# A change to a kernel

A Trainium2 kernel in raw Bass. Each change is traced through the code before it is run; then its result is given, and at the end why.

## The inputs

The reference program's inputs, by name, type and shape:

~~~text
x: float32 [100000, 96]
src: int32 [50000]
dst: int32 [50000]
edge_attr_32: float32 [50000, 32]
edge_attr_96: float32 [50000, 96]
L0_gnn_mW1: float32 [128, 96]
L0_gnn_mb1: float32 [96]
L0_gnn_mW2: float32 [96, 96]
L0_gnn_mb2: float32 [96]
L0_gnn_gW1: float32 [128, 96]
L0_gnn_gb1: float32 [96]
L0_gnn_gW2: float32 [96, 1]
L0_gnn_gb2: float32 [1]
L0_gnn_uW1: float32 [192, 96]
L0_gnn_ub1: float32 [96]
L0_gnn_uW2: float32 [96, 96]
L0_gnn_ub2: float32 [96]
L0_gnn_ln_g: float32 [96]
L0_gnn_ln_b: float32 [96]
L1_gnn_Wm1: float32 [192, 96]
L1_gnn_bm1: float32 [96]
L1_gnn_Wm2: float32 [96, 96]
L1_gnn_bm2: float32 [96]
L1_gnn_Wu1: float32 [192, 96]
L1_gnn_bu1: float32 [96]
L1_gnn_Wu2: float32 [96, 96]
L1_gnn_bu2: float32 [96]
L2_gnn_W: float32 [96, 96]
L2_gnn_b: float32 [96]
L3_gnn_W0: float32 [96, 96]
L3_gnn_b0: float32 [96]
L3_gnn_W1: float32 [96, 96]
L3_gnn_b1: float32 [96]
L3_gnn_W2: float32 [96, 96]
L3_gnn_b2: float32 [96]
~~~

## The kernel

This version passes the check below. Parts that the changes do not touch are left out, as marked.

~~~python
from contextlib import ExitStack
import concourse.bass as bass
from concourse import mybir
F32 = mybir.dt.float32
F16 = mybir.dt.float16
I32 = mybir.dt.int32
ALU = mybir.AluOpType
ACT = mybir.ActivationFunctionType
P = 128
D = 96
DA = 32
N = 100000
E = 50000
G = 4
GE = G * P
EG = 98
ET = EG * G
E_PAD = EG * GE
# ... lines 19 to 21 left out
HI, LO = 98, 1024
# ... lines 23 to 33 left out
    def __init__(self, sem, base=0):
        self.sem, self.base = sem, base
def need(eng, count, value):
    sem, base = (count.sem, count.base) if isinstance(count, Count) else (count, 0)
    if not isinstance(value, int) or value > 0:
        eng.wait_ge(sem, value + base)
class Group:
# ... lines 41 to 43 left out
    def shift(self, by):
        return Group(self.turn, self.c + by)
    def at(self, slots):
        return self.c % slots
    def use(self, slots):
        return self.c // slots if self.turn is None else self.turn * (UNROLL // slots) + self.c // slots
def landed(g, slots, dmas=1):
    return 16 * dmas * (g.use(slots) + 1)
def freed(g, slots, dmas=1):
    return 16 * dmas * g.use(slots)
def ended(n, slots, s, dmas=1):
# ... lines 55 to 57 left out
def pipelined(eng, n, stages):
    most = max(stage[1] for stage in stages)
    last = max([n + most] + [stage[2] for stage in stages if len(stage) > 2])
    first = (most + 2 * UNROLL - 1) // UNROLL * UNROLL
    turns = (n - 1 - first) // UNROLL
    def step(g):
        for stage, lag, *always in stages:
            if g.turn is not None or (always and g.c < always[0]) or (not always and 0 <= g.c - lag < n):
                stage(g.shift(-lag))
    for i in range(first):
        step(Group(None, i))
    with eng.Fori(0, turns) as turn:
        for c in range(UNROLL):
            step(Group(turn, first + c))
    for i in range(first + turns * UNROLL, last):
        step(Group(None, i))
def build(nc, a, out):
    with ExitStack() as ctx:
        def sb(name, shape, dt=F32):
            return ctx.enter_context(nc.sbuf_tensor(name, shape, dt))
        def sem(name):
            return ctx.enter_context(nc.semaphore(name))
        def dram(name, shape, dt=F32):
# ... lines 81 to 86 stand in the diff
        c1 = dram("c1", (E_PAD + 1, D))
        c2 = dram("c2", (E_PAD + 1, D))
        ident = sb("ident", [P, P])
        before = sb("before", [HI, HI])
# ... lines 91 to 93 left out
        home_i = sb("home_i", [HI, LO], I32)
        mw1 = sb("mw1", [D + DA, D])
# ... lines 96 to 101 stand in the diff
        wm2 = sb("wm2", [D + 1, D])
        wu1 = sb("wu1", [D, 2, D])
# ... lines 104 to 106 left out
        bias = sb("bias", [D, 5])
        rows = sb("rows", [P, 5, D])
# ... lines 109 to 114 stand in the diff
        src_at = sb("src_at", [P, ET])
        dst_at = sb("dst_at", [P, ET])
# ... lines 117 to 136 left out
        idx = sb("idx", [P, 6, 2, G], I32)
        idx_out = sb("idx_out", [P, 3, G], I32)
        got = sb("got", [P, 3, 2, GI, 2])
        xs = sb("xs", [P, 6, G, D])
        xd = sb("xd", [P, 6, G, D])
# ... lines 142 to 147 left out
        var = sb("var", [P, 3 * G])
# ... lines 149 to 152 left out
        res = sb("res", [P, 2, 3 * G])
        root1 = sb("root1", [P, 3 * G])
        rstd = sb("rstd", [P, 3, 3, G])
        nmr = sb("nmr", [P, 3, 3, G])
        scaled = sb("scaled", [P, 3, 2, G])
# ... lines 158 to 160 left out
        m1 = sb("m1", [D + 1, 2, GE])
        g1 = sb("g1", [D + 1, 2, GE])
        u1 = sb("u1", [D + 1, 2, GE])
        v1 = g1
# ... lines 165 to 175 stand in the diff
        yg = sb("yg", [P, 2, G, D])
        yx = sb("yx", [P, G, D])
        xb = sb("xb", [P, 3, G, D])
        dego = xb[0:HI, :, :, :].rearrange("p s c d -> p (s c d)")[:, 0:LO]
        xn = sb("xn", [P, 6, G, D])
        blk = xn[0:LB, 0:4, :, :].rearrange("p s c d -> p (s c d)").rearrange("p (k b e) -> p k b e", k=3, b=4)
        xo = sb("xo", [P, 3, G, D])
        oo = sb("oo", [P, 3, G, D])
        bank = [ctx.enter_context(nc.psum_tensor(f"bank{i}", [P, 512], F32)) for i in range(8)]
        def tok(b, w=D):
            return b[:, 0:G * w].rearrange("p (a c) -> p a c", c=w)
# ... lines 187 to 203 left out
        sp_turn = sem("sp_turn")
        nd_made = sem("nd_made")
# ... lines 206 to 211 stand in the diff
            made = {}
            for name in counts:
                made[name] = Count(sem(f"{tag}_{name}")) if after is None else \
                    Count(after[name].sem, after[name].base + after["n"] * after["counts"][name])
            for name, (many, dmas) in slots.items():
                made[name] = []
                for s in range(many):
                    if after is None:
                        made[name].append(Count(sem(f"{tag}_{name}{s}")))
                        continue
                    extra = 16 if name == "attr" and s == (EG - 1) % many else 0
                    last = after[name][s]
                    base = last.base + ended(after["n"], many, s, after["slots"][name][1]) + extra
                    made[name].append(Count(last.sem, base))
            for name in own:
                made[name] = Count(sem(f"{tag}_{name}"))
            return dict(made, n=n, counts=counts, slots=slots)
# ... lines 229 to 249 stand in the diff
            return g.turn is None and g.c == n - 1
        def node_view(t, first):
# ... lines 252 to 260 left out
        def _(sp):
            def load(dst, src):
                sp.dma_start(dst, src).then_inc(weights_in, 16)
# ... lines 264 to 266 left out
            for st, name in ((st_s, "src"), (st_d, "dst")):
                sp.dma_start(st[0:whole, :], a[name][0:whole * ET].rearrange("(p t) -> p t", t=ET)).then_inc(staged, 16)
                sp.dma_start(st[whole:whole + 1, 0:E - whole * ET],
                             a[name][whole * ET:E].rearrange("(p t) -> p t", p=1)).then_inc(staged, 16)
            sp.wait_ge(staged, 64)
            sp.dma_start(srcp.rearrange("(p t) -> p t", t=ET), st_s[:]).then_inc(scratch_out, 16)
            sp.dma_start(dstp[1:1 + E_PAD].rearrange("(p t) -> p t", t=ET), st_d[:]).then_inc(scratch_out, 16)
# ... lines 274 to 279 stand in the diff
            load(gw1[:], a["L0_gnn_gW1"][:, :])
            for w, name, b in ((mw2, "L0_gnn_mW2", "L0_gnn_mb2"), (gw2, "L0_gnn_gW2", "L0_gnn_gb2"),
# ... lines 282 to 294 left out
            for k, name in enumerate(("L0_gnn_ln_g", "L0_gnn_ln_b", "L3_gnn_b0", "L3_gnn_b1", "L3_gnn_b2")):
                load(rows[:, k, :], a[name].partition_broadcast(P))
# ... lines 297 to 302 stand in the diff
                .then_inc(info_out, 16)
            def dense_load(g):
                need(sp, dn["upd"], 4 * (g.j - 5))
                sp.sem_inc(sp_turn, 1)
                need(sp, dn["xb"], g.j - 5)
                sp.sem_inc(sp_turn, 1)
                sp.dma_start(xd[:, g.at(6), :, :], node_view(a["x"], node_start(g.j))).then_inc(dn["x_in"][g.at(6)].sem, 16)
            def dense_store_x1(g):
                need(sp, dn["upd"], 4 * (g.j + 1))
                if is_last_group(g, NG):
                    before = g.shift(-1)
# ... lines 314 to 317 left out
            def dense_store_x2(g):
# ... lines 319 to 321 left out
                if is_last_group(g, NG):
                    before = g.shift(-1)
# ... lines 324 to 330 left out
            def edge_phase(ph, t, last, behind):
                attr = a["edge_attr_32"] if ph is e0 else a["edge_attr_96"]
                into = hs[:, :, :, D:D + DA] if ph is e0 else drop[:, :, :, :]
                def edge_load(g):
                    s = g.at(3)
                    if ph is e0:
                        need(sp, ph["tr"], g.j - 2)
                        sp.sem_inc(sp_turn, 1)
# ... lines 339 to 349 stand in the diff
                        rest = E - first - full * P
                        sp.dma_start(into[:, s, 0:full, :], attr[first:first + full * P, :]
                                     .rearrange("(c p) d -> p c d", p=P)).then_inc(ph["attr"][s].sem, 16)
# ... lines 353 to 369 stand in the diff
                    source = e1 if k == 0 else conv[0]
                    for s in range(3):
                        need(sp, source["x_out"][s], ended(EG, 3, s))
# ... lines 373 to 389 stand in the diff
                def conv_store(g):
                    need(sp, ph["upd"], 2 * (g.j + 1))
                    sp.sem_inc(sp_turn, 1)
# ... lines 393 to 401 stand in the diff
                need(sp, conv[2]["x_out"][s], ended(EG, 3, s))
                need(sp, conv[3]["scattered"][s], ended(EG, 3, s, G))
# ... lines 404 to 406 left out
        def _(pool):
            nc.gpsimd.memset(ident[:], 0.0).then_inc(consts, 1)
            nc.gpsimd.memset(before[:], 0.0).then_inc(consts, 1)
# ... lines 410 to 440 left out
                    .then_inc(dn["xb"].sem, 1)
# ... lines 442 to 476 left out
                        .then_inc(ph["xb"].sem, 1)
# ... lines 478 to 513 left out
                                            neg_half[:, 0:1].broadcast_to([P, G]), ALU.pow).then_inc(ph["std"].sem, 1)
# ... lines 515 to 517 left out
        def _(act):
            def normed(into, x, b, q):
                for c in range(G):
                    ins = nc.scalar.activation(into[:, c, :], x[:, c, :], ACT.Relu, bias=nmr[:, b, q, c:c + 1],
                                               scale=rstd[:, b, q, c:c + 1])
                return ins
            def hot_rows(g):
                need(act, counted, g.j - 1)
                for which in range(2):
                    ins = nc.scalar.activation(apart[:, g.at(2), which, :], iota_hi[:], ACT.Square,
                                               bias=hi_of[:, which, bass.ds(g.j, 1)], scale=-1.0)
# ... lines 529 to 537 left out
                normed(hd[:, g.at(3), :, :], xd[:, g.at(6), :, :], g.at(3), 0).then_inc(dn["norm"].sem, 1)
# ... lines 539 to 542 left out
            def norm_y(g):
# ... lines 544 to 546 left out
                for c in range(G):
                    ins = nc.scalar.activation(yg[:, g.at(2), c, :], y[:, g.at(2), c, :], ACT.Identity,
                                               bias=nmr[:, b, 1, c:c + 1], scale=rstd[:, b, 1, c:c + 1])
# ... lines 550 to 554 left out
            def gelu1(g):
                need(act, dn["z1"], g.j + 1)
                need(act, dn["u1"], g.j - 1)
                nc.scalar.activation(u1[0:D, g.at(2), :], bank[1][0:D, :], ACT.Gelu, bias=bias[:, 2:3])\
                    .then_inc(dn["g1"].sem, 1)
            def evac2(g):
                need(act, dn["t2"], g.j + 1)
                need(act, dn["z2"], g.j - 1)
                nc.scalar.activation(hsT[0:D, g.at(2), :], bank[3][0:D, :], ACT.Copy).then_inc(dn["r2"].sem, 1)
            def relu2(g):
                need(act, dn["z2"], g.j + 1)
                need(act, dn["u2"], g.j - 1)
                nc.scalar.activation(v1[0:D, g.at(2), :], bank[4][0:D, :], ACT.Relu, bias=bias[:, 4:5])\
                    .then_inc(dn["g2"].sem, 1)
# ... lines 569 to 587 stand in the diff
                    b = g.shift(2).at(3)
                    need(act, ph["root"], ROOT * (g.j + 2 + 1))
# ... lines 590 to 593 left out
                    normed(hd[:, g.at(6), :, :], xd[:, g.at(6), :, :], b, 1).then_inc(ph["norm"].sem, 1)
                def evac(g):
# ... lines 596 to 599 left out
                    nc.scalar.activation(hdT[:, g.at(6), :], bank[1][0:D, :], ACT.Copy).then_inc(ph["trr"].sem, 1)
                def hidden(g):
                    need(act, ph["hid"], g.j + 1)
                    need(act, ph["tok"], g.j - 1)
                    if first:
                        nc.scalar.activation(m1[0:D, g.at(2), :], bank[2][0:D, :], ACT.Gelu, bias=bias[:, 0:1])
                        nc.scalar.activation(g1[0:D, g.at(2), :], bank[3][0:D, :], ACT.Gelu, bias=bias[:, 1:2])\
                            .then_inc(ph["act"].sem, 1)
# ... lines 608 to 634 stand in the diff
                def rows_in(g):
                    b = g.at(3)
                    need(act, ph["seg"], g.j - 1)
                    if k == 0:
                        need(act, ph["nmr"], g.j + 1)
                        normed(msg[:, g.at(2), :, 0:D], xs[:, g.at(6), :, :], b, 0).then_inc(ph["h"].sem, 1)
# ... lines 641 to 645 left out
                    for c in range(G):
                        if k == 1:
                            ins = nc.scalar.activation(msg[:, g.at(2), c, 0:D], xs[:, g.at(6), c, :], ACT.Relu,
                                                       bias=scaled[:, b, 1, c:c + 1], scale=scaled[:, b, 0, c:c + 1])
                        else:
                            ins = nc.scalar.activation(msg[:, g.at(2), c, 0:D], xs[:, g.at(6), c, :], ACT.Relu,
                                                       scale=now[:, g.at(6), 0, c:c + 1])
# ... lines 653 to 659 stand in the diff
            pe.wait_ge(consts, 7)
            for k in range(3):
# ... lines 662 to 681 left out
            def products(into, w, x, done):
                nc.tensor.matmul(into, w, x, start=True, stop=True).then_inc(done.sem, 1)
# ... lines 684 to 688 left out
                ins.then_inc(dn["t1"].sem, 1)
# ... lines 690 to 722 left out
            for ph in (e0, e1):
                first = ph is e0
                def tr(g):
# ... lines 726 to 734 left out
                    ins.then_inc(ph["tr"].sem, 1)
                def hid(g):
                    need(pe, ph["trr"], g.j + 1)
                    need(pe, ph["act"], g.j)
                    if first:
                        nc.tensor.matmul(bank[2][0:D, :], mw1[:], hsT[:, g.at(2), :], start=True, stop=True)
                        products(bank[3][0:D, :], gw1[:], hsT[:, g.at(2), :], ph["hid"])
                    else:
# ... lines 743 to 770 stand in the diff
                        .then_inc(ph["z"].sem, 1)
                def upd_u(g):
                    need(pe, ph["g"], g.j + 1)
                    need(pe, ph["upd"], 5 * (g.j - 1) + 1 if first else g.j)
                    for c in range(G):
                        ins = nc.tensor.matmul(tok(bank[7])[:, c, :], u1[:, g.at(2), c * P:(c + 1) * P],
# ... lines 777 to 804 stand in the diff
            nc.vector.memset(st_s[:], NO_NODE).then_inc(pad_set, 1)
            nc.vector.memset(st_d[:], NO_NODE).then_inc(pad_set, 1)
# ... lines 807 to 816 left out
            nc.vector.memset(aggT[:, 2, :], 0.0).then_inc(const_step, 1)
# ... lines 818 to 824 left out
            for k in range(3):
                dve.wait_ge(blk_t, k + 1)
                nc.vector.tensor_copy(cols[:, k, :], bank[0][:, 0:ET]).then_inc(col_step, 1)
# ... lines 828 to 833 stand in the diff
            nc.vector.tensor_scalar(out_at[:], cols[:, 1, :], -FAR, None, ALU.add)
            nc.vector.tensor_scalar(in_tab[:], cols[:, 1, :], 0.0, None, ALU.is_ge).then_inc(col_step, 1)
# ... lines 836 to 839 left out
            nc.vector.tensor_tensor(is_last[:], is_last[:], in_tab[:], ALU.mult).then_inc(col_step, 1)
# ... lines 841 to 844 left out
            nc.vector.tensor_tensor(out_at[:], out_at[:], is_last[:], ALU.mult).then_inc(col_step, 1)
# ... lines 846 to 874 left out
            def degree_roots(into, of, scratch, done):
                p, q, r, t = scratch
                v = nc.vector
                def then(ins, step):
                    ins.then_inc(done, 1)
                    dve.wait_ge(done, step)
# ... lines 881 to 889 left out
                then(v.scalar_tensor_tensor(out=into, in0=q, scalar=CUBE[2], in1=t, op0=ALU.add, op1=ALU.mult), 10)
            x_flat = [b[:, :, :, :].rearrange("p s c d -> p (s c d)") for b in (xs, xd, hd)]
# ... lines 892 to 897 stand in the diff
                    ins = nc.vector.bn_stats(stats[:, q, c, :], x[:, c, :])
                ins.then_inc(step.sem, 1)
                need(dve, step, at + 1)
                dve.sem_inc(dve_turn, 1)
# ... lines 902 to 905 left out
                dve.sem_inc(dve_turn, 1)
            def roots_of(ph, readers):
                def roots(g):
# ... lines 909 to 951 left out
            def update_y(step, g, hd_slot, u_bank, per, b, q):
                nc.vector.tensor_tensor(y[:, g.at(2), :, :], hd[:, hd_slot, :, :], tok(u_bank), ALU.add)\
                    .then_inc(step.sem, 1)
                need(dve, step, per * g.j + 1)
                moments(y[:, g.at(2), :, :], mv[:, b, q, :, :], q, step, per * g.j + 1)
            def update_x(ph, g, lag, per, q, into, shifted):
                b = g.shift(lag).at(3)
                need(dve, ph["root"], ROOT * (g.j + lag + 1))
                dve.sem_inc(dve_turn, 1)
                for c in range(G):
                    ins = nc.vector.scalar_tensor_tensor(out=yg[:, g.at(2), c, :], in0=y[:, g.at(2), c, :],
                                                         scalar=mv[:, b, q, c, 0:1], in1=rows[:, 0, :],
                                                         op0=ALU.subtract, op1=ALU.mult)
                ins.then_inc(ph["upd"].sem, 1)
                need(dve, ph["upd"], per * g.j + 4)
                for c in range(G):
                    ins = nc.vector.scalar_tensor_tensor(out=into[:, c, :], in0=yg[:, g.at(2), c, :],
                                                         scalar=rstd[:, b, q, c:c + 1], in1=shifted[:, c, :],
                                                         op0=ALU.mult, op1=ALU.add)
                ins.then_inc(ph["upd"].sem, 1)
# ... lines 972 to 985 left out
                    .then_inc(dn["upd"].sem, 1)
                need(dve, dn["upd"], 4 * g.j + 1)
                nc.vector.tensor_tensor(xn[:, g.at(6), :, :], yx[:], xb[:, g.at(3), :, :], ALU.add)\
                    .then_inc(dn["upd"].sem, 1)
# ... lines 990 to 1003 left out
                    .then_inc(dn["idx"].sem, 1)
# ... lines 1005 to 1011 left out
            def read_dense(g):
                done = ((dn["norm"], g.j - 2), (dn["norm_y"], g.j - 4), (dn["norm2"], g.j - 6))
# ... lines 1014 to 1024 left out
            nc.vector.tensor_scalar(in_tab[:], row_src[:], float(E_PAD), float(E_PAD + N), ALU.is_lt, ALU.mult)\
                .then_inc(idx_step, 1)
# ... lines 1027 to 1074 stand in the diff
                def take_idx(g):
                    s = g.at(6)
                    need(dve, ph["xs"][s], freed(g, 6, G))
                    need(dve, ph["xd"][s], freed(g, 6, G))
                    dve.sem_inc(dve_turn, 1)
                    nc.vector.tensor_copy(idx[:, s, 0, :], (src_at if first else row_src)[:, bass.ds(g.j * G, G)])
                    nc.vector.tensor_copy(idx[:, s, 1, :], (dst_at if first else row_dst)[:, bass.ds(g.j * G, G)])\
                        .then_inc(ph["idx"].sem, 1)
                def edge_moments(g):
# ... lines 1084 to 1086 left out
                    dve.sem_inc(dve_turn, 1)
# ... lines 1088 to 1090 left out
                    ins.then_inc(ph["mom"].sem, 1)
                    need(dve, ph["mom"], 2 * g.j + 1)
                    dve.sem_inc(dve_turn, 1)
                    for q in range(2):
                        for c in range(G):
# ... lines 1096 to 1101 stand in the diff
                    need(dve, ph["seg"], g.j - 1)
                    nc.vector.tensor_tensor(msg[:, g.at(2), :, 0:D], tok(bank[4], D + 1)[:, :, 0:D],
                                            drop[:, g.at(3), :, :], ALU.mult).then_inc(ph["msg"].sem, 1)
# ... lines 1105 to 1116 stand in the diff
                        .then_inc(ph["upd"].sem, 1)
                def read_rows(g):
                    return ((ph["norm"], g.j - 4 if g.turn is not None else min(g.j - 4, EG)),)
                if not first:
                    for s in range(3):
# ... lines 1122 to 1134 stand in the diff
            for k, ph in enumerate(conv):
                m = D + 1 if k == 0 else D
                where = (row_src, row_src3, row_srcc, row_srcc)[k]
                before_ph = e1 if k == 0 else conv[k - 1]
                for s in range(3):
# ... lines 1140 to 1147 stand in the diff
                    need(dve, ph["h"], g.j - 5)
                    need(dve, ph["upd"], 2 * (g.j - 5))
                    dve.sem_inc(dve_turn, 1)
# ... lines 1151 to 1153 left out
                    nc.vector.tensor_copy(idx[:, s, 0, :], where[:, bass.ds(g.j * G, G)]).then_inc(ph["idx"].sem, 1)
                def row_moments(g):
                    need(dve, ph["xs"][g.at(6)], landed(g, 6, G))
                    dve.sem_inc(dve_turn, 1)
# ... lines 1158 to 1161 left out
                        .then_inc(ph["var"].sem, 1)
# ... lines 1163 to 1169 left out
                        .then_inc(ph["nmr"].sem, 1)
# ... lines 1171 to 1175 left out
                        .then_inc(ph["scaled"].sem, 1)
                def finish(g):
# ... lines 1178 to 1189 left out
                        nc.vector.tensor_copy(deg[:, bass.ds(g.j * G, G)], u[:, :, D]).then_inc(ph["upd"].sem, 1)
# ... lines 1191 to 1195 left out
                        ins.then_inc(ph["upd"].sem, 1)
# ... lines 1197 to 1202 left out
                    if k < 3:
                        ins.then_inc(ph["upd"].sem, 2)
                        return
                    ins.then_inc(ph["upd"].sem, 1)
                    nc.vector.tensor_copy(idx_out[:, o, :], out_at[:, bass.ds(g.j * G, G)])
                    need(dve, ph["upd"], 2 * g.j + 1)
# ... lines 1209 to 1219 stand in the diff
_INS = ['x', 'src', 'dst', 'edge_attr_32', 'edge_attr_96',
        'L0_gnn_mW1', 'L0_gnn_mb1', 'L0_gnn_mW2', 'L0_gnn_mb2', 'L0_gnn_gW1', 'L0_gnn_gb1', 'L0_gnn_gW2',
# ... lines 1222 to 1241 left out
~~~

## The check

Each version is built for the chip and then run in the instruction-level simulator with its race detector on. The run must end, and the outputs must be finite and agree with the reference within bounds. A version can fail by a data race, a semaphore race, a deadlock, NaN or inf, wrong values, a read of memory that it has not written, or a refusal by the build. The simulator fills memory that was never written with NaN and refuses most reads of bytes that still belong to an earlier tile.

## Change 1, to the kernel above

~~~diff
--- before.py
+++ after.py
@@ -81,6 +81,7 @@
             return nc.dram_tensor(name, shape, dt, kind="Internal").ap()
         srcp = dram("srcp", (E_PAD,), I32)
         dstp = dram("dstp", (E_PAD + 2,), I32)
+        goes_d = dram("goes_d", (E_PAD,))
         info_d = dram("info_d", (HI * LO, 2))
         t1 = dram("t1", (E_PAD + N, D))
         t2 = dram("t2", (E_PAD + N + E_PAD, D))
@@ -96,6 +97,7 @@
         gw1 = sb("gw1", [D + DA, D])
         mw2 = sb("mw2", [D + 1, D])
         gw2 = sb("gw2", [D + 1, 1])
+        gw2_wide = sb("gw2_wide", [D + 1, D])
         uw1 = sb("uw1", [D, 2, D])
         uw2 = sb("uw2", [D + 1, D])
         wm1 = sb("wm1", [D, 2, D])
@@ -109,6 +111,8 @@
         relu_b2 = sb("relu_b2", [P, D])
         st_s = sb("st_s", [P, ET], I32)
         st_d = sb("st_d", [P, ET], I32)
+        st_p = sb("st_p", [P, ET], I32)
+        st_goes = sb("st_goes", [P, ET])
         edge_pad = sb("edge_pad", [1, 2], I32)
         blk_i = sb("blk_i", [LB, 3, 4, P], I32)
         cols = sb("cols", [P, 3, ET])
@@ -165,11 +169,10 @@
         gate = sb("gate", [P, 2, 2, G])
         now = sb("now", [P, 6, 2, G])
         msg = sb("msg", [P, 2, G, D + 1])
-        same = sb("same", [P, 3, G, P])
-        iota_lo_i = same[:, 0:2, :, :].rearrange("p s c e -> p (s c e)").bitcast(I32)
-        goes_on = sb("goes_on", [P, 3, G, P])
-        minus_prev = sb("minus_prev", [P, 3, G])
-        dst_row = sb("dst_row", [P, 3, GE + 1], I32)
+        goes = sb("goes", [P, 3, GE])
+        iota_lo_i = goes[:, 0:2, :].rearrange("p s e -> p (s e)").bitcast(I32)
+        tanh_g = sb("tanh_g", [D, 2, GE])
+        msgT = sb("msgT", [D, 2, GE])
         drop = sb("drop", [P, 3, G, D])
         aggT = sb("aggT", [D + 1, 3, GE])
         y = sb("y", [P, 2, G, D])
@@ -206,6 +209,9 @@
         ns_made = sem("ns_made")
         dve_turn = sem("dve_turn")
         rows_ready = sem("rows_ready")
+        prev_in = sem("prev_in")
+        goes_made = sem("goes_made")
+        goes_out = sem("goes_out")
         idx_step = sem("idx_step")
         n_weights = [0]
         def Phase(tag, n, counts, slots, own=(), after=None):
@@ -229,21 +235,19 @@
         dn = Phase("dense", NG, dict(norm=1, mom=2, t1=1, r1=1, z1=1, g1=1, u1=1, upd=4, yu=3, t2=1, r2=1, z2=1, g2=1,
                                      u2=1, fin=1, norm2=1, norm_y=1, xb=1, oo=1, idx=1, kept=1),
                    dict(x_in=(6, 1), x1_out=(6, 1), x2_out=(3, 1), o_out=(3, 1), got=(3, 2 * GI)), ["root"])
-        e0 = Phase("edge", EG, dict(idx=1, mom=2, norm=1, same=2, on=2, tr=1, trr=1, hid=1, act=1, tok=1, msg=3, seg=1,
-                                    agg=G, z=1, g=1, u=1, upd=5, xb=1),
-                   dict(xs=(6, G), xd=(6, G), attr=(3, 1), dst=(3, 1), x_out=(3, 1)), ["root0"])
-        e1 = Phase("edge", EG, dict(e0["counts"], on=0, msg=1, upd=1, xb=0), e0["slots"], ["root1"], after=e0)
-        e0["by_act"], e1["by_act"] = True, False
+        e0 = Phase("edge", EG, dict(idx=1, mom=2, norm=1, tr=1, trr=1, hid=1, act=1, tok=1, gate=1, msg=1, seg=0,
+                                    agg=1, z=1, g=1, u=1, upd=5, xb=1),
+                   dict(xs=(6, G), xd=(6, G), attr=(3, 1), goes=(3, 1), x_out=(3, 1)), ["root0"])
+        e1 = Phase("edge", EG, dict(e0["counts"], gate=0, seg=1, upd=1, xb=0), e0["slots"], ["root1"], after=e0)
         e0["root"], e1["root"] = e0["root0"], e1["root1"]
         conv = []
         for k in range(4):
             conv.append(Phase(
-                "conv", EG, dict(idx=1, mom=2 if k < 2 else 0, var=k < 2, std=k < 2, nmr=k < 2, scaled=1 if k == 1 else 0, same=2, on=2 * (k < 2), h=1, seg=1,
-                                 agg=G, u=1, upd=2),
-                dict(xs=(6, G), dst=(3, 1), res=(6, 1 if k in (0, 3) else 0), x_out=(3, 1 if k < 3 else 0),
+                "conv", EG, dict(idx=1, mom=2 if k < 2 else 0, var=k < 2, std=k < 2, nmr=k < 2, scaled=1 if k == 1 else 0, h=1, seg=1,
+                                 agg=1, u=1, upd=2),
+                dict(xs=(6, G), goes=(3, 1), res=(6, 1 if k in (0, 3) else 0), x_out=(3, 1 if k < 3 else 0),
                      scattered=(3, G if k == 3 else 0)),
                 after=conv[k - 1] if k else None))
-            conv[k]["by_act"] = k < 2
         def node_start(j):
             return min(j * GE, N - GE) if isinstance(j, int) else j * GE
         def is_last_group(g, n):
@@ -274,6 +278,7 @@
             sp.dma_start(dstp[0:1].rearrange("(p t) -> p t", p=1), edge_pad[:, 0:1]).then_inc(scratch_out, 16)
             sp.dma_start(dstp[E_PAD + 1:E_PAD + 2].rearrange("(p t) -> p t", p=1), edge_pad[:, 1:2]).then_inc(scratch_out, 16)
             sp.wait_ge(scratch_out, 64)
+            sp.dma_start(st_p[:], dstp[0:E_PAD].rearrange("(p t) -> p t", t=ET)).then_inc(prev_in, 16)
             for k, flat in enumerate((srcp, dstp[1:1 + E_PAD], dstp[2:2 + E_PAD])):
                 sp.dma_start(blk_i[:, k, :, :], flat.rearrange("(b t p) -> t b p", t=LB, p=P)).then_inc(blocks_in, 16)
             load(mw1[:], a["L0_gnn_mW1"][:, :])
@@ -297,6 +302,8 @@
             sp.wait_ge(weights_in, 16 * n_weights[0])
             for c, k in ((c1, 2), (c2, 3)):
                 sp.dma_start(c[E_PAD:E_PAD + 1, :], rows[0:1, k, :]).then_inc(rows_ready, 16)
+            sp.wait_ge(goes_made, 1)
+            sp.dma_start(goes_d.rearrange("(p t) -> p t", t=ET), st_goes[:]).then_inc(goes_out, 16)
             sp.wait_ge(table_step, 7)
             sp.wait_ge(ns_made, 10)
             sp.dma_start(info_d.rearrange("(h l) c -> h (l c)", l=LO), info[:].rearrange("h l c -> h (l c)"))\
@@ -339,11 +346,8 @@
                     else:
                         need(sp, ph["msg"], g.j - 2)
                         sp.sem_inc(sp_turn, 1)
-                    need(sp, ph["same"], 2 * (g.j - 2))
+                    need(sp, ph["agg"], g.j - 2)
                     sp.sem_inc(sp_turn, 1)
-                    if ph["by_act"]:
-                        need(sp, ph["on"], 2 * (g.j - 2))
-                        sp.sem_inc(sp_turn, 1)
                     first = g.j * GE
                     if is_last_group(g, EG):
                         full = (E - first) // P
@@ -353,17 +357,16 @@
                         sp.dma_start(into[0:rest, s, full, :], attr[E - rest:E, :]).then_inc(ph["attr"][s].sem, 16)
                     else:
                         sp.dma_start(into[:, s, :, :], edge_view(attr, first)).then_inc(ph["attr"][s].sem, 16)
-                    sp.dma_start(dst_row[:, s, :], dstp[bass.ds(first, GE + 1)].partition_broadcast(P))\
-                        .then_inc(ph["dst"][s].sem, 16)
+                    sp.dma_start(goes[0:D, s, :], goes_d[bass.ds(first, GE)].partition_broadcast(D))\
+                        .then_inc(ph["goes"][s].sem, 16)
                 def edge_store(g):
                     need(sp, ph["upd"], last * (g.j + 1))
                     sp.sem_inc(sp_turn, 1)
                     sp.dma_start(edge_view(t, g.j * GE), xo[:, g.at(3), :, :]).then_inc(ph["x_out"][g.at(3)].sem, 16)
                 pipelined(sp, EG, [(edge_load, 1), (edge_store, behind)])
             need(sp, dn["t2"], NG)
-            edge_phase(e0, t1, 5, 9)
-            need(sp, e0["on"], 2 * EG)
-            sp.sem_inc(sp_turn, 1)
+            sp.wait_ge(goes_out, 16)
+            edge_phase(e0, t1, 5, 8)
             edge_phase(e1, t2, 1, 7)
             for k, ph in enumerate(conv):
                 if k in (0, 3):
@@ -373,17 +376,14 @@
                 if k == 0:
                     need(sp, e1["upd"], EG)
                 def conv_load(g):
-                    need(sp, ph["same"], 2 * (g.j - 2))
+                    need(sp, ph["agg"], g.j - 2)
                     sp.sem_inc(sp_turn, 1)
-                    if ph["by_act"]:
-                        need(sp, ph["on"], 2 * (g.j - 2))
-                        sp.sem_inc(sp_turn, 1)
                     if k in (0, 3):
                         sp.sem_inc(sp_turn, 1)
                         need(sp, ph["upd"], 2 * (g.j - 5))
                     sp.sem_inc(sp_turn, 1)
-                    sp.dma_start(dst_row[:, g.at(3), :], dstp[bass.ds(g.j * GE, GE + 1)].partition_broadcast(P))\
-                        .then_inc(ph["dst"][g.at(3)].sem, 16)
+                    sp.dma_start(goes[:, g.at(3), :], goes_d[bass.ds(g.j * GE, GE)].partition_broadcast(P))\
+                        .then_inc(ph["goes"][g.at(3)].sem, 16)
                     if k in (0, 3):
                         first = g.j * GE + (E_PAD + N if k == 3 else 0)
                         sp.dma_start(xd[:, g.at(6), :, :], edge_view(t2, first)).then_inc(ph["res"][g.at(6)].sem, 16)
@@ -393,9 +393,7 @@
                     t, first = ((t2, E_PAD + N), (c1, 0), (c2, 0))[k]
                     sp.dma_start(edge_view(t, g.j * GE + first), xo[:, g.at(3), :, :])\
                         .then_inc(ph["x_out"][g.at(3)].sem, 16)
-                need(sp, e1["same"] if k == 0 else conv[k - 1]["same"], 2 * EG)
-                if k in (1, 2):
-                    need(sp, conv[k - 1]["on"], 2 * EG)
+                need(sp, e1["agg"] if k == 0 else conv[k - 1]["agg"], EG)
                 pipelined(sp, EG, [(conv_load, 1)] + ([(conv_store, 7)] if k < 3 else []))
             for s in range(3):
                 need(sp, conv[1]["x_out"][s], ended(EG, 3, s))
@@ -569,19 +567,6 @@
             act.wait_ge(const_step, 1)
             act.wait_ge(weights_in, 16 * n_weights[0])
             pipelined(act, NG, [(gelu1, 1), (relu2, 5), (norm1, 0), (norm2, 4), (evac1, 0), (norm_y, 2), (evac2, 4)])
-            def goes_on_of(ph):
-                def carries(g):
-                    s = g.at(3)
-                    need(act, ph["same"], 2 * (g.j + 1))
-                    need(act, ph["agg"], G * (g.j - 2))
-                    for c in range(G):
-                        ins = nc.scalar.activation(goes_on[:, s, c, :], dst_row[:, s, 1 + c * P:1 + (c + 1) * P],
-                                                   ACT.Square, bias=minus_prev[:, s, c:c + 1])
-                    ins.then_inc(ph["on"].sem, 1)
-                    need(act, ph["on"], 2 * g.j + 1)
-                    nc.scalar.activation(goes_on[:, s, :, :], goes_on[:, s, :, :], ACT.Relu, bias=1.0, scale=-1.0)\
-                        .then_inc(ph["on"].sem, 1)
-                return carries
             for ph in (e0, e1):
                 first = ph is e0
                 def norms(g):
@@ -608,27 +593,18 @@
                     else:
                         nc.scalar.activation(m1[0:D, g.at(2), :], bank[2][0:D, :], ACT.Relu, bias=bias[:, 3:4])\
                             .then_inc(ph["act"].sem, 1)
-                def message(g):
-                    mg = tok(bank[4], D + 1)
+                def half_gate(g):
                     need(act, ph["tok"], g.j + 1)
-                    nc.scalar.activation(gate[:, g.at(2), 0, :], mg[:, :, D], ACT.Tanh, scale=0.5)\
-                        .then_inc(ph["msg"].sem, 1)
-                    need(act, ph["msg"], 3 * g.j + 1)
-                    nc.scalar.activation(gate[:, g.at(2), 1, :], gate[:, g.at(2), 0, :], ACT.Copy, scale=0.5, bias=0.5)\
-                        .then_inc(ph["msg"].sem, 1)
-                    need(act, ph["seg"], g.j - 1)
-                    need(act, ph["msg"], 3 * g.j + 2)
-                    for c in range(G):
-                        ins = nc.scalar.activation(msg[:, g.at(2), c, 0:D], mg[:, c, 0:D], ACT.Copy,
-                                                   scale=gate[:, g.at(2), 1, c:c + 1])
-                    ins.then_inc(ph["msg"].sem, 1)
+                    need(act, ph["msg"], g.j - 1)
+                    nc.scalar.activation(tanh_g[:, g.at(2), :], bank[5][0:D, :], ACT.Tanh, scale=0.5)\
+                        .then_inc(ph["gate"].sem, 1)
                 def update_act(g):
                     need(act, ph["z"], g.j + 1)
                     need(act, ph["u"], g.j - 1)
                     nc.scalar.activation(u1[0:D, g.at(2), :], bank[6][0:D, :], ACT.Gelu if first else ACT.Relu,
                                          bias=bias[:, 2:3] if first else bias[:, 4:5]).then_inc(ph["g"].sem, 1)
                 if first:
-                    pipelined(act, EG, [(norms, 2), (message, 4), (update_act, 6), (hidden, 3), (evac, 2), (goes_on_of(ph), 3)])
+                    pipelined(act, EG, [(half_gate, 4), (update_act, 5), (norms, 2), (hidden, 3), (evac, 2)])
                 else:
                     pipelined(act, EG, [(norms, 2), (evac, 2), (update_act, 5), (hidden, 2)])
             for k, ph in enumerate(conv):
@@ -653,7 +629,7 @@
                     ins.then_inc(ph["h"].sem, 1)
                 if k >= 2:
                     need(act, ph["idx"], 1)
-                pipelined(act, EG, [(rows_in, 3), (goes_on_of(ph), 2)] if k < 2 else [(rows_in, 3)])
+                pipelined(act, EG, [(rows_in, 3)])
         @block.tensor
         def _(pe):
             pe.wait_ge(weights_in, 16 * n_weights[0])
@@ -743,28 +719,26 @@
                         nc.tensor.matmul(bank[2][0:D, :], wm1[:, 0, :], hsT[0:D, g.at(2), :], start=True, stop=False)
                         nc.tensor.matmul(bank[2][0:D, :], wm1[:, 1, :], hdT[:, g.at(6), :], start=False, stop=True)\
                             .then_inc(ph["hid"].sem, 1)
-                def tokens(g):
+                def messages(g):
                     need(pe, ph["act"], g.j + 1)
-                    need(pe, ph["msg"], 3 * g.j if first else g.j)
-                    mg = tok(bank[4], D + 1)
-                    for c in range(G):
-                        ins = nc.tensor.matmul(mg[:, c, 0:D], m1[:, g.at(2), c * P:(c + 1) * P],
-                                               (mw2 if first else wm2)[:], start=True, stop=True)
-                        if first:
-                            ins = nc.tensor.matmul(mg[:, c, D:D + 1], g1[:, g.at(2), c * P:(c + 1) * P], gw2[:],
-                                                   start=True, stop=True)
+                    need(pe, ph["msg"], g.j)
+                    if first:
+                        nc.tensor.matmul(bank[5][0:D, :], gw2_wide[:], g1[:, g.at(2), :], start=True, stop=True)
+                        products(bank[4][0:D, :], mw2[:], m1[:, g.at(2), :], ph["tok"])
+                        return
+                    for c in range(G):
+                        ins = nc.tensor.matmul(tok(bank[4])[:, c, :], m1[:, g.at(2), c * P:(c + 1) * P], wm2[:],
+                                               start=True, stop=True)
                     ins.then_inc(ph["tok"].sem, 1)
-                def seg(g):
-                    need(pe, ph["msg"], 3 * (g.j + 1) if first else g.j + 1)
-                    need(pe, ph["same"], 2 * (g.j + 1))
-                    need(pe, ph["agg"], G * g.j)
-                    for c in range(G):
-                        ins = nc.tensor.matmul(bank[5][0:D, c * P:(c + 1) * P], msg[:, g.at(2), c, 0:D],
-                                               same[:, g.at(3), c, :], start=True, stop=True)
+                def turn_messages(g):
+                    need(pe, ph["msg"], g.j + 1)
+                    need(pe, ph["agg"], g.j)
+                    for c in range(G):
+                        ins = nc.tensor.transpose(bank[5][0:D, c * P:(c + 1) * P], msg[:, g.at(2), c, 0:D], ident[:])
                     ins.then_inc(ph["seg"].sem, 1)
                 def upd_z(g):
                     w = uw1 if first else wu1
-                    need(pe, ph["agg"], G * (g.j + 1))
+                    need(pe, ph["agg"], g.j + 1)
                     need(pe, ph["g"], g.j)
                     nc.tensor.matmul(bank[6][0:D, :], w[:, 0, :], hdT[:, g.at(6), :], start=True, stop=False)
                     nc.tensor.matmul(bank[6][0:D, :], w[:, 1, :], aggT[0:D, g.at(3), :], start=False, stop=True)\
@@ -777,28 +751,26 @@
                                                (uw2 if first else wu2)[:], start=True, stop=True)
                     ins.then_inc(ph["u"].sem, 1)
                 if first:
-                    pipelined(pe, EG, [(seg, 5), (tokens, 4), (upd_u, 7), (upd_z, 6), (hid, 3), (tr, 2)])
+                    pipelined(pe, EG, [(messages, 4), (upd_u, 6), (upd_z, 5), (hid, 3), (tr, 2)])
                 else:
-                    pipelined(pe, EG, [(seg, 4), (tokens, 3), (tr, 2), (upd_z, 5), (hid, 2), (upd_u, 5)])
+                    pipelined(pe, EG, [(turn_messages, 4), (messages, 3), (tr, 2), (upd_z, 5), (hid, 2), (upd_u, 5)])
                 need(pe, ph["upd"], (5 if first else 1) * EG)
             for k, ph in enumerate(conv):
                 m = D + 1 if k == 0 else D
-                def seg(g):
+                def turn_rows(g):
                     need(pe, ph["h"], g.j + 1)
-                    need(pe, ph["same"], 2 * (g.j + 1))
-                    need(pe, ph["agg"], G * (g.j - 1))
-                    for c in range(G):
-                        ins = nc.tensor.matmul(bank[g.at(2)][0:m, c * P:(c + 1) * P], msg[:, g.at(2), c, 0:m],
-                                               same[:, g.at(3), c, :], start=True, stop=True)
+                    need(pe, ph["agg"], g.j - 1)
+                    for c in range(G):
+                        ins = nc.tensor.transpose(bank[g.at(2)][0:m, c * P:(c + 1) * P], msg[:, g.at(2), c, 0:m], ident[:])
                     ins.then_inc(ph["seg"].sem, 1)
                 def apply_w(g):
-                    need(pe, ph["agg"], G * (g.j + 1))
+                    need(pe, ph["agg"], g.j + 1)
                     need(pe, ph["upd"], 2 * (g.j - 1))
                     for c in range(G):
                         ins = nc.tensor.matmul(tok(bank[2 + g.at(2)], m)[:, c, :], aggT[0:m, g.at(3), c * P:(c + 1) * P],
                                                w2[:] if k == 0 else w3[:, k - 1, :], start=True, stop=True)
                     ins.then_inc(ph["u"].sem, 1)
-                pipelined(pe, EG, [(seg, 4), (apply_w, 5)])
+                pipelined(pe, EG, [(turn_rows, 4), (apply_w, 5)])
                 need(pe, ph["upd"], 2 * EG)
         @block.vector
         def _(dve):
@@ -828,6 +800,9 @@
             dve.wait_ge(col_step, 3)
             nc.vector.tensor_scalar(src_at[:], cols[:, 0, :], 0.0, None, ALU.max)
             nc.vector.tensor_scalar(dst_at[:], cols[:, 1, :], 0.0, None, ALU.max)
+            dve.wait_ge(prev_in, 16)
+            nc.vector.tensor_tensor(st_goes[:], st_d[:], st_p[:], ALU.is_equal).then_inc(goes_made, 1)
+            dve.wait_ge(goes_made, 1)
             nc.vector.tensor_copy(st_s[:], cols[:, 0, :])
             nc.vector.tensor_copy(st_d[:], cols[:, 1, :])
             nc.vector.tensor_tensor(is_last[:], cols[:, 1, :], cols[:, 2, :], ALU.not_equal)
@@ -892,6 +867,8 @@
             degree_roots(info[:, :, 1], dego,
                          [b[0:HI, i * LO:(i + 1) * LO] for b in x_flat[0:2] for i in range(2)], ns_made)
             dve.wait_ge(weights_in, 16 * n_weights[0])
+            nc.vector.tensor_scalar(uw1[:, 1, :], uw1[:, 1, :], 0.5, None, ALU.mult)
+            nc.vector.tensor_copy(gw2_wide[:], gw2[:, 0:1].broadcast_to([D + 1, D]))
             nc.vector.tensor_scalar(relu_b2[:], rows[:, 4, :], 0.0, None, ALU.max).then_inc(idx_step, 1)
             def moments(x, into, q, step, at):
                 for c in range(G):
@@ -1027,48 +1004,17 @@
             dve.wait_ge(idx_step, 2)
             nc.vector.tensor_tensor(row_src3[:], row_src[:], in_tab[:], ALU.add).then_inc(idx_step, 1)
             dve.wait_ge(idx_step, 3)
-            def match_of(ph):
-                def match(g):
-                    s = g.at(3)
-                    need(dve, ph["dst"][s], landed(g, 3))
-                    need(dve, ph["seg"], g.j - 2)
-                    need(dve, ph["agg"], G * (g.j - 2))
+            def sums_of(ph, source, made, m, done):
+                def sums(g):
+                    s, before = g.at(3), (g.at(3) + 2) % 3
+                    need(dve, made, g.j + 1)
+                    need(dve, ph["goes"][s], landed(g, 3))
+                    need(dve, done, g.j - 2)
                     dve.sem_inc(dve_turn, 1)
-                    here = dst_row[:, s, 1:1 + GE].rearrange("p (c e) -> p c e", e=P)
-                    nc.vector.tensor_tensor(
-                        same[:, s, :, :], here,
-                        cols[:, 1, bass.ds(g.j * G, G)].unsqueeze(2).broadcast_to([P, G, P]),
-                        ALU.is_equal).then_inc(ph["same"].sem, 1)
-                    if not ph["by_act"]:
-                        nc.vector.tensor_tensor(
-                            goes_on[:, s, :, :], here,
-                            dst_row[:, s, 0:GE].rearrange("p (c e) -> p c e", e=P)[:, :, 0:1].broadcast_to([P, G, P]),
-                            ALU.is_equal).then_inc(ph["same"].sem, 1)
-                        return
-                    need(dve, ph["on"], 2 * (g.j - 2))
-                    dve.sem_inc(dve_turn, 1)
-                    nc.vector.tensor_scalar(
-                        minus_prev[:, s, :], dst_row[:, s, 0:GE].rearrange("p (c e) -> p c e", e=P)[:, :, 0],
-                        -1.0, None, ALU.mult).then_inc(ph["same"].sem, 1)
-                return match
-            def sums_of(ph, b, m, done):
-                def sums(g):
-                    s = g.at(3)
-                    need(dve, ph["seg"], g.j + 1)
-                    if ph["by_act"]:
-                        need(dve, ph["on"], 2 * (g.j + 1))
-                    else:
-                        need(dve, ph["same"], 2 * (g.j + 1))
-                    need(dve, done, g.j - 2)
-                    need(dve, ph["agg"], G * g.j)
-                    dve.sem_inc(dve_turn, 1)
-                    for c in range(G):
-                        carried = aggT[0:m, s, c * P - 1:c * P] if c else aggT[0:m, (s + 2) % 3, GE - 1:GE]
-                        if c:
-                            need(dve, ph["agg"], G * g.j + c)
-                        nc.vector.scalar_tensor_tensor(
-                            out=aggT[0:m, s, c * P:(c + 1) * P], in0=goes_on[0:m, s, c, :], scalar=carried,
-                            in1=b(g)[0:m, c * P:(c + 1) * P], op0=ALU.mult, op1=ALU.add).then_inc(ph["agg"].sem, 1)
+                    need(dve, ph["agg"], g.j)
+                    nc.vector.tensor_tensor_scan(aggT[0:m, s, :], goes[0:m, s, :], source(g),
+                                                 aggT[0:m, before, GE - 1:GE], ALU.mult, ALU.add)\
+                        .then_inc(ph["agg"].sem, 1)
                 return sums
             for ph in (e0, e1):
                 first = ph is e0
@@ -1096,6 +1042,12 @@
                             ins = nc.vector.bn_aggr(mv[:, b, q, c, :], stats[:, q, c, :])
                     ins.then_inc(ph["mom"].sem, 1)
                     need(dve, ph["mom"], 2 * g.j + 2)
+                def times_gate(g):
+                    need(dve, ph["gate"], g.j + 1)
+                    need(dve, ph["agg"], g.j - 1)
+                    nc.vector.scalar_tensor_tensor(out=msgT[:, g.at(2), :], in0=tanh_g[:, g.at(2), :], scalar=1.0,
+                                                   in1=bank[4][0:D, :], op0=ALU.add, op1=ALU.mult)\
+                        .then_inc(ph["msg"].sem, 1)
                 def times_drop(g):
                     need(dve, ph["tok"], g.j + 1)
                     need(dve, ph["attr"][g.at(3)], attr_landed(g))
@@ -1105,12 +1057,12 @@
                 def new_y(g):
                     need(dve, ph["u"], g.j + 1)
                     dve.sem_inc(dve_turn, 1)
-                    update_y(ph["upd"], g, g.at(6), bank[7], 5, g.shift(8).at(3), 2)
+                    update_y(ph["upd"], g, g.at(6), bank[7], 5, g.shift(7).at(3), 2)
                 def new_x(g):
                     need(dve, ph["x_out"][g.at(3)], freed(g, 3))
                     if first:
                         need(dve, ph["xb"], g.j + 1)
-                        update_x(ph, g, 8, 5, 2, xo[:, g.at(3), :, :], xn[:, g.at(6), :, :])
+                        update_x(ph, g, 7, 5, 2, xo[:, g.at(3), :, :], xn[:, g.at(6), :, :])
                         return
                     need(dve, ph["u"], g.j + 1)
                     nc.vector.tensor_tensor(xo[:, g.at(3), :, :], xd[:, g.at(6), :, :], tok(bank[7]), ALU.add)\
@@ -1122,13 +1074,13 @@
                         need(dve, e0["x_out"][s], ended(EG, 3, s))
                     nc.vector.memset(aggT[:, 2, GE - 1:GE], 0.0).then_inc(idx_step, 1)
                     dve.wait_ge(idx_step, 4)
-                sums = sums_of(ph, lambda g: bank[5], D, ph["z"])
-                roots = (roots_of(ph, read_rows), 0, EG + (8 if first else 2))
+                roots = (roots_of(ph, read_rows), 0, EG + (7 if first else 2))
                 if first:
-                    stages = [(take_idx, 0), (edge_moments, 2), (match_of(ph), 3), (new_y, 8), roots, (sums, 5), (new_x, 8)]
+                    sums = sums_of(ph, lambda g: msgT[:, g.at(2), :], ph["msg"], D, ph["z"])
+                    stages = [(take_idx, 0), (edge_moments, 2), (new_y, 7), roots, (times_gate, 4), (sums, 4), (new_x, 7)]
                 else:
-                    stages = [(take_idx, 0), (edge_moments, 2), roots, (match_of(ph), 2), (new_x, 6),
-                              (times_drop, 3), (sums, 4)]
+                    sums = sums_of(ph, lambda g: bank[5][0:D, :], ph["seg"], D, ph["z"])
+                    stages = [(take_idx, 0), (edge_moments, 2), roots, (new_x, 6), (times_drop, 3), (sums, 4)]
                 pipelined(dve, EG, stages)
                 need(dve, ph["z"], EG)
                 need(dve, ph["norm"], EG)
@@ -1140,8 +1092,6 @@
                     need(dve, before_ph["x_out"][s], ended(EG, 3, s))
                 nc.vector.memset(aggT[:, 2, GE - 1:GE], 0.0).then_inc(idx_step, 1)
                 dve.wait_ge(idx_step, 5 + k)
-                if k in (1, 2):
-                    need(dve, conv[k - 1]["on"], 2 * EG)
                 def take_idx(g):
                     s = g.at(6)
                     need(dve, ph["xs"][s], freed(g, 6, G))
@@ -1209,11 +1159,11 @@
                     nc.vector.scalar_tensor_tensor(out=xo[:, o, :, :], in0=y[:, g.at(2), :, :], scalar=0.0,
                                                    in1=xd[:, s, :, :], op0=ALU.max, op1=ALU.add)\
                         .then_inc(ph["upd"].sem, 1)
-                sums = sums_of(ph, lambda g: bank[g.at(2)], m, ph["u"])
+                sums = sums_of(ph, lambda g: bank[g.at(2)][0:m, :], ph["seg"], m, ph["u"])
                 stages = [(minus_mean, 3)] if k < 2 else []
                 stages += [(times_ns, 3)] if k == 1 else []
                 stages += [(row_moments, 2)] if k < 2 else []
-                pipelined(dve, EG, [(take_idx, 0)] + stages + [(match_of(ph), 2), (sums, 4), (finish, 5)])
+                pipelined(dve, EG, [(take_idx, 0)] + stages + [(sums, 4), (finish, 5)])
                 if k == 0:
                     need(dve, ph["upd"], 2 * EG)
                     degree_roots(nd[:], deg[:], [x_flat[2][:, i * ET:(i + 1) * ET] for i in range(4)], nd_made)
~~~

### Trace

1. Hunks in order.
- 81–111: DRAM `goes_d`; SBUF `gw2_wide`, `st_p`, `st_goes`.
- 165: `same`, `goes_on`, `minus_prev`, `dst_row` go; `goes`, `tanh_g`, `msgT` come; `iota_lo_i` moves onto `goes`.
- 206–229: new semaphores; `agg` becomes 1 per group; `dst` slots become `goes`; e0 gets `gate`, with `seg=0`.
- 274–393 (SP): loads `st_p`, stores `goes_d`, loads `goes` per group; waits on `same`/`on` become `agg`.
- 569–653 (ACT): `carries` and `message` go; `half_gate` reads bank 5.
- 743–801 (PE): `messages` (banks 4, 5), `turn_messages` (bank 5), `turn_rows` (banks 0, 1).
- 828–892 (DVE): `st_goes`; halves `uw1[:, 1, :]`; fills `gw2_wide`.
- 1027–1209 (DVE): scan in `sums`, `times_gate`, new lags.

2. Space. Removed per partition: 6144 + 6144 + 48 + 6156 = 18492 bytes. Added: 384 + 1568 + 1568 + 6144 + 4096 + 4096 = 17856. The total shrinks by 636 bytes.

3. Is `st_goes` right, and can its set-up deadlock? SP waits `scratch_out` 64, then issues `st_p` from `dstp[0:E_PAD]`, which is the destination list moved back by one. DVE waits `prev_in` 16, compares `st_d` with `st_p`, increments `goes_made` and waits for it before `tensor_copy(st_d[:], ...)` overwrites its input. SP's wait on `goes_made` comes after the `blk_i` loads that DVE needs for `cols`, so no cycle appears. The DMAs that read `st_s` and `st_d` had ended by `scratch_out` 64. Closed.

4. Does the reload of `goes` overtake a reader? The load of group j waits `agg` ≥ j-2, so groups 0..j-3 are done. Group 3 into slot 0 waits for 1, group 50 for 48, group 97 for 95. Between e0 and e1 the `on` wait is gone, but the last `edge_store` waits `upd` 5·98 = 490, and that follows `z`, which follows `agg` 98. Before each conv SP waits for the previous phase's `agg` at EG. `iota_lo_i` needs 1024 words, and `goes[:, 0:2, :]` has 2·512. SP has also passed `table_step` 7 and the dense phase before the first `goes` load. These places hold.

5. The scan: state = goes·state + message, with initial `aggT[0:m, before, GE-1:GE]`. Group 0 takes slot 2's zeroed column; group 1 takes slot 0; group 97 (slot 1) takes slot 0. Column 0 of a group needs the preceding group's last column, and `need(dve, ph["agg"], g.j)` waits for it. A run's last row holds the full sum. `is_last` is built from `not_equal` against the next destination, so partial sums stand only in rows that are not last. Operands start at partition 0, and at most one tensor input is in PSUM, as the Trainium skill's PSUM page requires of VectorE. Legal and ordered.

6. The e0 gate. `messages` writes bank 5 with `gw2_wide`, then bank 4 with `mw2`, and increments `tok` on the second. TensorE matmuls complete in program order, per the Trainium skill's TensorE page, so `half_gate` may read bank 5 after `tok`. `times_gate` waits `gate` ≥ j+1 and reads bank 4. `messages(j+1)` waits `msg` ≥ j+1, which frees both banks. `tanh_g` slot 0 at group 2 waits `msg` ≥ 1, so group 0 is consumed. `msgT` slot reuse waits `agg` ≥ j-1. (tanh + 1)·m is twice the sigmoid product, and `uw1[:, 1, :]` times 0.5 cancels it. Values and order agree.

7. The e1 messages. The new writer is `nc.tensor.matmul(tok(bank[4])[:, c, :], m1[...], wm2[:], ...)`. With `tok(b, w=D)` the step is 96, so chunks occupy columns 0–95, 96–191, 192–287 and 288–383. The reader is `times_drop`. The hunk at 1096 covers six old lines, through `need(dve, ph["attr"]...)` at 1101; the next hunk starts at 1105. Lines 1102–1104 are therefore unchanged: `nc.vector.tensor_tensor(msg[:, g.at(2), :, 0:D], tok(bank[4], D + 1)[:, :, 0:D],`. That view steps 97. Does another line bring writer and reader back to one step? The old writer used `mg = tok(bank[4], D + 1)`, and that name is gone; no printed line does so.

8. Group 0 of e1 by hand. Chunk 0 reads 0–95, correct. Chunk 1 reads 97–192: feature d gets feature d+1, and the last gets chunk 2's feature 0. Chunk 2 reads 194–289, two columns off. Chunk 3 reads 291–386, three off, and columns 384–386 are outside everything `messages` writes in e1. The same holds at group 50 and group 97.

9. What stands in bank 4, columns 384–386, across 128 partitions? In e0, `products(bank[4][0:D, :], ...)` fills partitions 0–95 over all 512 columns, so finite stale values stand there. For partitions 96–127, the old e0 `tokens` wrote `mg[:, c, 0:D]` and `mg[:, c, D:D + 1]` on all 128 partitions up to column 387; the new e0 code does not. The printed dense readers of bank 4 use `bank[4][0:D, :]`. Some set-up matmuls are left out, so an earlier full-height write cannot be excluded, but none is printed. On the printed lines 32 partitions × 3 words are never written, and the simulator holds NaN there.

10. Following it: `times_drop` multiplies those words by `drop`, giving NaN in `msg[96:128, 0, 3, 93:96]`. `turn_messages` transposes through `ident` into bank 5, the scan carries NaN along `aggT`, and `upd_z` contracts over features, so whole rows of z become NaN and reach t2 and the convs. If a left-out write covered those words, the shifted features would still give wrong finite values.

11. Remaining places. `turn_rows` alternates banks 0 and 1, waiting `agg` ≥ j-1. Its [128, 97] input transposes to [97, 128], and `apply_w` reads `aggT[0:m]`. Conv loads fill `goes` on all 128 partitions, enough for m = 97. e0's shift of 7 matches `new_y` and `new_x` at lag 7. No further fault appears.

12. Weighing: the 96-against-97 step in bank 4 is certain on every schedule and is no ordering fault. Its first trace should be non-finite data from the three unwritten columns in e1's group 0; plain wrong values are the fallback if those words were filled earlier. The forecast is failure by NaN, with an unwritten read as its source.

Verdict before the run: it produces NaN or inf (chance of passing: 4 in 100).

### Result

The version read memory that it had not written, or went out of bounds.

~~~text
RuntimeError: Attempt to read data for psum tensor bank4 (id: 5) accessed memory that's partially uninitialized
~~~

## Trying a fix

Steps 7 to 9 found this fault: `bank4` in the message is the bank whose reader in `times_drop` steps by `D + 1` = 97 while `messages` writes by 96. The reader must take `tok(bank[4])`, since the gate column it skipped is gone.

~~~diff
--- before.py
+++ after.py
@@ -1053,5 +1053,5 @@
                     need(dve, ph["attr"][g.at(3)], attr_landed(g))
                     need(dve, ph["seg"], g.j - 1)
-                    nc.vector.tensor_tensor(msg[:, g.at(2), :, 0:D], tok(bank[4], D + 1)[:, :, 0:D],
+                    nc.vector.tensor_tensor(msg[:, g.at(2), :, 0:D], tok(bank[4]),
                                             drop[:, g.at(3), :, :], ALU.mult).then_inc(ph["msg"].sem, 1)
                 def new_y(g):
~~~

Reader and writer now share the default step of 96, so `times_drop` reads exactly columns 0 to 383 on 128 partitions, all written by `messages` of the same group before `tok`. No count, wait or space total changes. What remains is a fault hidden behind this stop: everything from e1's first product onward, the `turn_messages` transposes and scans of e1 and the four convs, has not yet run. Their printed waits and shapes agree, so a pass is expected. Chance of passing: 87 in 100.

The patched version passed the check.

The run confirms that step 96 in `times_drop` lets the version pass; it was not run on a chip. The patch cures the fault, adds no wait and gives up nothing of the change. The sentence "The reader must take `tok(bank[4])`" before the run is too strong: the e1 write in `messages` could take `tok(bank[4], D + 1)[:, c, 0:D]` instead (not run). The change's hunks were not run singly, so none is proven alone.

## Why change 1 failed

The deciding rule comes from the check: a version fails by a read of memory that it has not written. Before the change the old writer's `mg = tok(bank[4], D + 1)` served both phases, so the same reader line was safe. A chip would be harmed too (not run): nothing there refuses the read, and by the code's arithmetic the messages would be built from shifted features.

The trace in hindsight. Steps 7 to 9 decided the case. The manner of failing was forecast wrongly: step 12 is false in "Its first trace should be non-finite data". The simulator refused the read of `bank4`, so the spread of NaN in step 10 never happened, and the verdict of NaN or inf named the wrong failure.

Recounted, the 18492 and 17856 bytes, the column ranges and the semaphore values hold.

Step 9 left open whether left-out set-up matmuls had written those words earlier; the message settles that at least part of the bytes read was unwritten. The patched version changes only the reader's view, so the closings in steps 3 to 6 and 11 stand under the check.

To carry over. When a change re-lays a buffer, such as a PSUM bank, with another chunk step, compare the writer's view with every reader's view, unchanged lines included, and count the last chunk's columns and the partitions filled. A simulator that refuses most unwritten reads stops at the refused read, before any NaN spreads from it.
